# A change to a kernel

A Trainium2 kernel in raw Bass. Each change is traced through the code before it is run; then its result is given, and at the end why.

## The inputs

The reference program's inputs, by name, type and shape:

~~~text
x: float32 [16, 128, 256]
ctx_1024: float32 [16, 128, 256]
L0_attn_Q_w: float32 [16, 256, 64]
L0_attn_Q_b: float32 [16, 64]
L0_attn_K_w: float32 [16, 256, 64]
L0_attn_K_b: float32 [16, 64]
L0_attn_V_w: float32 [16, 256, 64]
L0_attn_V_b: float32 [16, 64]
L0_attn_O_w: float32 [16, 64, 256]
L0_attn_O_b: float32 [256]
L0_xattn_Wq: float32 [256, 1024]
L0_xattn_Wkv: float32 [256, 2048]
L0_xattn_Wout: float32 [1024, 256]
L0_xattn_bout: float32 [256]
L0_ffn_gate_w: float32 [8, 256]
L0_ffn_up_w: float32 [8, 256, 256]
L0_ffn_up_b: float32 [8, 256]
L0_ffn_down_w: float32 [8, 256, 256]
L0_ffn_down_b: float32 [8, 256]
L0_ffn_sh_up_w: float32 [256, 256]
L0_ffn_sh_up_b: float32 [256]
L0_ffn_sh_down_w: float32 [256, 256]
L0_ffn_sh_down_b: float32 [256]
~~~

## The kernel

This version passes the check below. Parts that the changes do not touch are left out, as marked.

~~~python
from contextlib import ExitStack
import concourse.bass as bass
from concourse import mybir
F32 = mybir.dt.float32
F32R = mybir.dt.float32r
U32 = mybir.dt.uint32
I32 = mybir.dt.int32
ALU = mybir.AluOpType
ACT = mybir.ActivationFunctionType
AX = mybir.AxisListType
P = 128
SEQS, S, D = 16, 128, 256
HEADS, DH = 16, 64
TOK = SEQS * S
KT = D // P
GROUP = 512
G = TOK // GROUP
GT = GROUP // P
QUADS = HEADS // 4
UNITS = QUADS * G
SLOTS = 2 * UNITS
SPQ = 2 * G
QW = 4 * DH
NX = 9
NE = 8
SCALE = DH ** -0.5
NEG = -1.0e30
EPS = 1e-5
ROOT_GUESS = float(0x5f3759df)
NEWTON = 3
INNER = HEADS * DH
IT = INNER // P
Q, K, V, O = range(4)
PARTS = (slice(Q, V), slice(V, O), slice(O, O + 1))
EPQ = NX // (QUADS - 1)
LAG = 2
CROSS, X2_TURN, ROUTE = 3, 5, 6
FRONT_STEPS = 22
BODY_STEPS = 47
FRONT, LAST, BOTH = slice(0, 1), slice(1, 2), slice(0, 2)
HALVES = 2 * NX - 1
def slices(i, n):
    return slice(i * n, (i + 1) * n)
def decoder_program(nc, x, x_t, ctx_t_in, w_quads, w_cross, w_experts, w_gate, col_bias, row_bias, down_bias,
                    out):
    st = ExitStack()
    with st:
        def sb(name, shape, dt=F32):
            return st.enter_context(nc.sbuf_tensor(name, shape, dt))
        def sem(name):
            return st.enter_context(nc.semaphore(name))
        xt_hi = sb("xt_hi", [P, KT, TOK], F32R)
        xt_lo = sb("xt_lo", [P, KT, TOK], F32R)
        xacc = sb("xacc", [P, TOK // P, D])
        w_raw = sb("w_raw", [P, 4, KT, QW])
        w_hi = sb("w_hi", [P, 4, KT, QW], F32R)
        w_lo = sb("w_lo", [P, 4, KT, QW], F32R)
        qkv = sb("qkv", [P, 12 * GROUP])
        probs = sb("probs", [P, 2, 2, GROUP])
        probs_t = sb("probs_t", [P, 2, GROUP])
        ot_hi = sb("ot_hi", [P, 2, GROUP], F32R)
        ot_lo = sb("ot_lo", [P, 2, GROUP], F32R)
# ... lines 63 to 69 left out
        cols = sb("cols", [P, 2 * IT + IT + 2 * NX])
        bcast = sb("bcast", [P, 2 * D])
        down_b = sb("down_b", [NX, D])
        ident = sb("ident", [P, P])
# ... lines 74 to 104 left out
        w_flat = w_raw[:, :, :, :].rearrange("p a k n -> p (a k n)")
        x1 = w_flat[:, 0:2 * GROUP].rearrange("p (t n) -> p t n", t=GT)
        ctx_t = w_flat[:, 2 * GROUP:4 * GROUP].rearrange("p (k n) -> p k n", k=KT)
        x2 = qkv[:, 0:2 * GROUP].rearrange("p (t n) -> p t n", t=GT)
        x2_t = qkv[:, 4 * GROUP:6 * GROUP].rearrange("p (k n) -> p k n", k=KT)
        yacc = qkv[:, 2 * GROUP:4 * GROUP].rearrange("p (t n) -> p t n", t=GT)
        hid = [probs[:, b, :, :] for b in range(2)]
        yout = probs_t[:, :, :].rearrange("p a n -> p (a n)").rearrange("p (t n) -> p t n", t=GT)
        hid_hi = [w_hi[:, 0:2, :, :].rearrange("p a k n -> p a (k n)"), ot_hi[:, :, :]]
        hid_lo = [w_lo[:, 0:2, :, :].rearrange("p a k n -> p a (k n)"), ot_lo[:, :, :]]
        bank = [st.enter_context(nc.psum_tensor(f"bank{i}", [P, GROUP], F32)) for i in range(8)]
        sc_bank = bank[0:2]
        tr_bank = bank[2:4]
        pv_bank = bank[4]
        pj_bank = bank[5:7]
# ... lines 120 to 127 left out
        in_cols, in_bcast, in_small, in_cross = sem("in_cols"), sem("in_bcast"), sem("in_small"), sem("in_cross")
        in_raw = [sem("in_raw_qk"), sem("in_raw_v"), sem("in_raw_o")]
        in_ex = [sem("in_up"), sem("in_down")]
        in_ctx, out_done = sem("in_ctx"), sem("out_done")
        consts_ready = sem("consts_ready")
        pool_step, pool_half = sem("pool_step"), sem("pool_half")
        xt_hi_ready, xt_ready, x_ready = sem("xt_hi_ready"), sem("xt_ready"), sem("x_ready")
        wvo_step, wvo_ready = sem("wvo_step"), sem("wvo_ready")
        w_split = [sem("w_split_qk"), sem("w_split_v"), sem("w_split_o")]
        ex_split = [sem("up_split"), sem("down_split")]
        proj_qk, proj_v, proj_o = sem("proj_qk"), sem("proj_v"), sem("proj_o")
        qk_ready, v_ready, o_added = sem("qk_ready"), sem("v_ready"), sem("o_added")
        scores, masked, exped = sem("scores"), sem("masked"), sem("exped")
        rsum_ready, probs_ready = sem("rsum_ready"), sem("probs_ready")
        transposed, pt_a, pt_b = sem("transposed"), sem("pt_a"), sem("pt_b")
        pv_done, ot_hi_ready, ot_ready = sem("pv_done"), sem("ot_hi_ready"), sem("ot_ready")
        dve_step = sem("dve_step")
        var_ready, rstd_ready, root_step = sem("var_ready"), sem("rstd_ready"), sem("root_step")
        cross_done, cross_used = sem("cross_done"), sem("cross_used")
        x2_ready, x2_tp, x2_t_ready, x2_split = sem("x2_ready"), sem("x2_tp"), sem("x2_t_ready"), sem("x2_split")
        x2_hi_ready = sem("x2_hi_ready")
        logit_done, shift_ready, exp_ready, comb_ready = (sem("logit_done"), sem("shift_ready"),
                                                          sem("exp_ready"), sem("comb_ready"))
        comb_tp, comb_t_ready = sem("comb_tp"), sem("comb_t_ready")
        bias_done, bias_used = sem("bias_done"), sem("bias_used")
        up_done, silu_done, hid_hi_done, hid_ready = sem("up_done"), sem("silu_done"), sem("hid_hi_done"), sem("hid_ready")
        hid_last_ready = sem("hid_last_ready")
        down_done, down_used, y_ready = sem("down_done"), sem("down_used"), sem("y_ready")
        block = st.enter_context(nc.Block())
        def wait_apart(eng, semaphore, value, *more):
            pairs = [(semaphore, value), *zip(more[::2], more[1::2])]
            pairs = [(s, v if isinstance(v, int) else eng.to_reg(v)) for s, v in pairs]
            eng.wait_ge(consts_ready, 3)
            if eng is nc.scalar:
                eng.wait_ge(in_cols, 16)
            for s, v in pairs:
                eng.wait_ge(s, v)
        def v_bias(s):
            return cols[:, bass.ds(s.qo2 * 2 + (2 * IT + s.pp), 1)]
        def three(pe, o, a_hi, a_lo, b_hi, b_lo, first, last):
            pe.matmul(o, a_hi, b_hi, start=first, stop=False)
            pe.matmul(o, a_hi, b_lo, start=False, stop=False)
            return pe.matmul(o, a_lo, b_hi, start=False, stop=last)
        def inverse_root(eng, which, step):
            v, r, q = var_eps[:, which, :], rstd[:, which, :], root_sq[:, which, :]
            step(eng.tensor_scalar(v, mv[:, which, :, 1], EPS, None, ALU.add))
            step(eng.tensor_scalar(r.bitcast(I32), v.bitcast(I32), -0.5, ROOT_GUESS, ALU.mult, ALU.add))
            for _ in range(NEWTON):
                step(eng.tensor_tensor(q, r, r, ALU.mult))
                step(eng.tensor_tensor(q, q, v, ALU.mult))
                step(eng.tensor_scalar(q, q, -0.5, 1.5, ALU.mult, ALU.add))
                step(eng.tensor_tensor(r, r, q, ALU.mult))
        class Slot:
            def __init__(s, t, pl):
                s.t, s.pl = t, pl
                s.static = t * SPQ + pl if isinstance(t, int) else None
                s.first = 0 if s.static is None else s.static
                s.par = pl % 2
                s.pp = pl % 2
                s.g = (pl // 2) % G
                s.ub = (pl // 2) % 2
                full = s.static is None
                p = s.static
                s.front = full or p < SLOTS
                s.back = full or 1 <= p <= SLOTS
                s.evac_o = full or 2 <= p <= SLOTS + 1
                s.proj = full or p // 2 + 1 < UNITS
                s.oproj = s.pp == 1 and (full or p >= 3)
                s.gn = (pl // 2 + 1) % G
                s.qn = t + (pl // 2 + 1) // G
                s.qo2 = t + (pl // 2 - 1) // G
                s.go = (pl // 2 - 1) % G
                s.qo = t + (pl // 2 - 1) // G
                s.one_bank = s.static is not None and s.static >= SLOTS - 1
            def n(s, per_slot, c):
                return s.t * (SPQ * per_slot) + (s.pl * per_slot + c)
            def u(s, per_unit, c):
                return s.t * (G * per_unit) + (s.pl // 2 * per_unit + c)
        def all_slots(eng, emit, behind={}):
            for p in range(3):
                emit(Slot(0, p))
                behind.get(p, lambda: None)()
            with eng.Fori(0, QUADS - 1) as t:
                for pl in range(3, 3 + SPQ):
                    emit(Slot(t, pl))
            for pl in range(3, SPQ + 2):
                emit(Slot(QUADS - 1, pl))
                behind.get((QUADS - 1) * SPQ + pl, lambda: None)()
        @block.sync
        def _(sp):
            def load_xt(b):
                src = x_t[:, slices(b, GROUP)].rearrange("(k p) n -> p k n", p=P)
                sp.dma_start(xt_raw[b], src).then_inc(in_xt[b], 16)
# ... lines 221 to 247 left out
            def load_ctx(g):
                src = ctx_t_in[:, bass.ds(g * GROUP, GROUP)].rearrange("(k p) n -> p k n", p=P)
                sp.dma_start(ctx_t, src).then_inc(in_ctx, 16)
            def store(g):
                if isinstance(g, int):
                    for half in range(2):
                        sp.wait_ge(y_ready, g + 1 + half)
                        dst = out[g * GROUP + half * 2 * P:g * GROUP + (half + 1) * 2 * P, :]
                        sp.dma_start(dst.rearrange("(t p) d -> p t d", p=P), yout[:, 2 * half:2 * half + 2, :]
                                     ).then_inc(out_done, 16)
                    return
                sp.wait_ge(y_ready, g + 1)
                dst = out[bass.ds(g * GROUP, GROUP), :].rearrange("(t p) d -> p t d", p=P)
                sp.dma_start(dst, yout).then_inc(out_done, 16)
# ... lines 262 to 271 left out
        def _(pool):
            nc.gpsimd.memset(ident[:, :], 0.0).then_inc(pool_step, 1)
            nc.gpsimd.memset(mask[:, :], 0.0).then_inc(pool_step, 1)
            pool.wait_ge(pool_step, 2)
            nc.gpsimd.affine_select(out=ident[:, :], in_=ident[:, :], compare_op=ALU.not_equal, fill=1.0, base=0,
                                    pattern=[[-1, P]], channel_multiplier=1).then_inc(consts_ready, 1)
            nc.gpsimd.affine_select(out=mask[:, :], in_=mask[:, :], compare_op=ALU.is_ge, fill=NEG, base=0,
                                    pattern=[[-1, P]], channel_multiplier=1).then_inc(consts_ready, 1)
            nc.gpsimd.iota(iota8[:, :, :], pattern=[[0, GT], [1, NE]], base=0, channel_multiplier=0,
                           allow_small_or_imprecise_dtypes=True).then_inc(consts_ready, 1)
            pool.wait_ge(in_bcast, 16)
            for b in range(G):
                tile = xacc[:, slices(b, GT), :]
                pool.wait_ge(in_x[b], 16)
                nc.gpsimd.tensor_tensor(tile, tile, bcast[:, 0:D].unsqueeze(1).to_broadcast([P, GT, D]), ALU.add
                                        ).then_inc(x_ready, 1)
            def split(hi, lo, raw, half, done):
                nc.gpsimd.tensor_copy(hi, raw).then_inc(half, 1)
                pool.wait_ge(half, done[1])
                nc.gpsimd.tensor_tensor(lo, raw, hi.bitcast(F32), ALU.subtract).then_inc(done[0], 1)
            steps_per_quad = len(PARTS) + 2 * EPQ
            def split_part(t, i, step):
                wait_apart(pool, in_raw[i], t * 16, (proj_qk, proj_v, proj_o)[i], t * (G * (4, 2, 2)[i]))
                part = PARTS[i]
                split(w_hi[:, part, :, :], w_lo[:, part, :, :], w_raw[:, part, :, :], pool_half,
                      (w_split[i], (t - 1) * steps_per_quad + step))
            with pool.Fori(1, QUADS) as t:
                split_part(t, 0, 1)
                split_part(t, 1, 2)
                for e3 in range(EPQ):
                    for i, (hi, lo) in enumerate(((up_hi, up_lo), (down_hi, down_lo))):
                        e = t * EPQ + (e3 - EPQ)
                        wait_apart(pool, in_ex[i], e * 16 + 16)
                        split(hi[:, bass.ds(e, 1), :].rearrange("p e n -> p (e n)"),
                              lo[:, bass.ds(e, 1), :].rearrange("p e n -> p (e n)"), ex_raw[:, i, :], pool_half,
                              (ex_split[i], (t - 1) * steps_per_quad + (2 * e3 + i + 3)))
                split_part(t, 2, steps_per_quad)
            def x2_lo(g):
                cols_g = bass.ds(g * GROUP, GROUP)
                for k in range(KT):
                    pool.wait_ge(x2_hi_ready, g * 2 + (k + 1))
                    pool.wait_ge(x2_t_ready, g * 2 + (k + 1))
                    nc.gpsimd.tensor_tensor(xt_lo[:, k, cols_g], x2_t[:, k, :], xt_hi[:, k, cols_g].bitcast(F32),
                                            ALU.subtract).then_inc(x2_split, 1)
            def hidden_lo(g, front):
                for e in range(NX):
                    for m in range(2 if e < NX - 1 else 1):
                        pool.wait_ge(hid_hi_done, g * (2 * NX) + (2 * e + m + 1))
                        nc.gpsimd.tensor_tensor(hid_lo[e % 2][:, m, :], hid[e % 2][:, m, :],
                                                hid_hi[e % 2][:, m, :].bitcast(F32), ALU.subtract).then_inc(hid_ready, 1)
                    if front and e == X2_TURN:
                        x2_lo(g + 1)
            roots = 2 + 4 * NEWTON
            done = 0
            def root_wait(ins):
                nonlocal done
                done += 1
                ins.then_inc(rstd_ready if done % roots == 0 else root_step, 1)
                if done % roots != 0:
                    pool.wait_ge(root_step, done - done // roots)
            for i in range(2):
                pool.wait_ge(var_ready, i + 1)
                inverse_root(nc.gpsimd, FRONT, root_wait)
            x2_lo(0)
            hidden_lo(0, True)
            with pool.Fori(1, G - 1) as g:
                hidden_lo(g, True)
            hidden_lo(G - 1, False)
        @block.tensor
        def _(pe):
            def project_qk(part, pair, g, o):
                for k in range(KT):
                    mm = three(pe, o, w_hi[:, part, k, slices(pair, P)], w_lo[:, part, k, slices(pair, P)],
                               xt_hi[:, k, slices(g, GROUP)], xt_lo[:, k, slices(g, GROUP)], k == 0, k == KT - 1)
                mm.then_inc(proj_qk, 1)
            def project_v(half, g, o):
                for j in range(2):
                    tok = slices(g * GT + half * 2 + j, P)
                    for k in range(KT):
                        mm = three(pe, o[:, slices(j, QW)], xt_hi[:, k, tok], xt_lo[:, k, tok],
                                   w_hi[:, V, k, :], w_lo[:, V, k, :], k == 0, k == KT - 1)
                mm.then_inc(proj_v, 1)
            def project_o(half, o):
                for j in range(2):
                    tok = slices(half * 2 + j, P)
                    for k in range(KT):
                        mm = three(pe, o[:, slices(j, D)], ot_hi[:, k, tok], ot_lo[:, k, tok],
                                   w_hi[:, O, k, :], w_lo[:, O, k, :], k == 0, k == KT - 1)
                mm.then_inc(proj_o, 1)
# ... lines 361 to 373 left out
            def cross_weights(r):
                pe.wait_ge(in_cross, 16 * (r + 1))
                for i in range(2):
                    for m in range(KT):
                        mm = pe.matmul(bank[7][:, slices(m, D)], ex_raw[:, 0, i * D + m * P:i * D + (m + 1) * P],
                                       ex_raw[:, 1, slices(i, D)], start=(r == 0 and i == 0 and m == 0),
                                       stop=(r == G - 1 and i == 1), skip_group_check=True)
                mm.then_inc(wvo_step, 1)
            def slot(s):
# ... lines 383 to 413 left out
                def score(h):
                    if h == 0:
                        pe.wait_ge(qk_ready, s.u(4, 4))
                    if s.first > 0 or s.static is None:
                        pe.wait_ge(masked, s.n(8, -4 + 4 * h))
                    for j in range(GT):
                        rows_h = slices(h, DH)
                        mm = pe.matmul(sc_bank[h][:, slices(j, P)], qt[s.ub][rows_h, s.pp, slices(j, P)],
                                       kt[s.ub][rows_h, s.pp, slices(j, P)], start=True, stop=True)
                    mm.then_inc(scores, 1)
                def turn(h):
                    pe.wait_ge(probs_ready, s.n(2, h - 1))
                    if s.static is None or s.static >= 2:
                        pe.wait_ge((pt_a, pt_b)[h], s.n(1, -1))
                    for j in range(GT):
                        mm = pe.transpose(tr_bank[h][:, slices(j, P)], probs[:, 1 - s.par, h, slices(j, P)], ident[:, :])
                    mm.then_inc(transposed, 1)
# ... lines 431 to 444 left out
                if s.back:
                    pe.wait_ge(pt_a, s.n(1, 0))
                    pe.wait_ge(pt_b, s.n(1, 0))
                    pe.wait_ge(v_ready, s.u(2, 2 if s.pp == 1 else 0))
                    if s.static is None or s.static >= 2:
                        pe.wait_ge(ot_ready, s.n(1, -1))
# ... lines 451 to 457 left out
                fill(3)
            def cross(g, half):
                if half == 0:
                    pe.wait_ge(in_ctx, g * 16 + 16)
                    pe.wait_ge(wvo_ready, 1)
                if isinstance(g, int) and g == 0:
                    o = fr_bank[1]
                    if half == 1:
                        pe.wait_ge(cross_used, 1)
                else:
                    o = fr_bank[half]
                    pe.wait_ge(bias_used, g * 2)
                for j in range(2):
                    for k in range(KT):
                        mm = pe.matmul(o[:, slices(j, D)], ctx_t[:, k, slices(2 * half + j, P)], wvo[:, k, :],
                                       start=(k == 0), stop=(k == KT - 1))
                mm.then_inc(cross_done, 1)
            def x2_turn(g):
                pe.wait_ge(x2_ready, g + 1)
                if isinstance(g, int) and g == 0:
                    pe.wait_ge(o_added, 2 * UNITS - 4)
                for k in range(KT):
                    for j in range(GT):
                        mm = pe.transpose(fr_bank[k][:, slices(j, P)], x2[:, j, slices(k, P)], ident[:, :])
                mm.then_inc(x2_tp, 1)
            def route(g):
                pe.wait_ge(x2_t_ready, g * 2 + 2)
                pe.wait_ge(x2_hi_ready, g * 2 + 2)
                for j in range(GT):
                    for k in range(KT):
                        mm = pe.matmul(fr_bank[0][:, slices(j, NE)], x2_t[:, k, slices(j, P)], gate[:, k, :],
                                       start=(k == 0), stop=(k == KT - 1))
                mm.then_inc(logit_done, 1)
            def comb_turn(g):
                pe.wait_ge(comb_ready, g + 1)
                for j in range(GT):
                    mm = pe.matmul(fr_bank[1][0:NX, slices(j, P)], comb[:, j, :], ident[:, :], start=True, stop=True)
                mm.then_inc(comb_tp, 1)
            def bias(g):
                pe.wait_ge(comb_t_ready, g + 1)
                for j in range(GT):
                    mm = pe.matmul(fr_bank[j // 2][:, slices(j % 2, D)], comb_t[:, slices(j, P)], down_b[:, :],
                                   start=True, stop=True)
                    if j % 2 == 1:
                        mm.then_inc(bias_done, 1)
            def up(g, e):
                if e == 0:
                    pe.wait_ge(x2_split, g * 2 + 2)
                if isinstance(g, int) and g == 0 and e < 2:
                    if e == 0:
                        pe.wait_ge(masked, 8 * SLOTS)
                        pe.wait_ge(ex_split[0], NX)
                        pe.wait_ge(ex_split[1], NX)
                    else:
                        pe.wait_ge(pt_a, SLOTS)
                        pe.wait_ge(pt_b, SLOTS)
                else:
                    before = {0: 0, 1: -1}.get(e, e - 1)
                    pe.wait_ge(silu_done, g * (2 * NX) + 2 * before)
                for m in range(2):
                    for k in range(KT):
                        c = slice(k * D + m * P, k * D + (m + 1) * P)
                        cols_g = bass.ds(g * GROUP, GROUP)
                        mm = three(pe, up_bank[e % 2][m][:, :], up_hi[:, e, c], up_lo[:, e, c],
                                   xt_hi[:, k, cols_g], xt_lo[:, k, cols_g], k == 0, k == KT - 1)
                    mm.then_inc(up_done, 1)
            def down(g, e):
# ... lines 525 to 527 left out
                for half in range(2):
                    if isinstance(g, int) and g == 0 and e == 0:
                        if half == 0:
                            pe.wait_ge(ot_ready, SLOTS)
                        else:
                            pe.wait_ge(o_added, 2 * UNITS)
                    else:
                        pe.wait_ge(down_used, g * (2 * NX) + (2 * e - 1 + half))
                    for j in (2 * half, 2 * half + 1):
# ... lines 537 to 541 left out
            def ffn_and_front(g, front, started=0):
                for e in range(NX + LAG):
                    if started <= e < NX:
                        up(g, e)
                    if e == 1:
                        comb_turn(g)
                    if e == 2:
                        bias(g)
                    if e >= LAG:
                        down(g, e - LAG)
                    if front and e == CROSS:
                        cross(g + 1, 0)
                        cross(g + 1, 1)
                    if front and e == X2_TURN:
                        x2_turn(g + 1)
                    if front and e == ROUTE:
                        route(g + 1)
            pe.wait_ge(in_small, 32)
            cross_weights(0)
            all_slots(pe, slot, {0: lambda: cross_weights(1), 1: lambda: cross_weights(2),
                                 2: lambda: cross_weights(3),
                                 27: lambda: cross(0, 0), 28: lambda: cross(0, 1), 30: lambda: x2_turn(0),
                                 32: lambda: up(0, 1)})
            ffn_and_front(0, True, started=2)
            with pe.Fori(1, G - 1) as g:
                ffn_and_front(g, True)
            ffn_and_front(G - 1, False)
        @block.scalar
        def _(act):
            act.wait_ge(table_ready, 1)
            nc.scalar.activation(root_sq[:, 0, :], root_sq[:, 0, :], ACT.Exp)
            act.dma_start(cols[:, :], col_bias).then_inc(in_cols, 16)
            act.dma_start(down_b[:, :], down_bias).then_inc(in_small, 16)
            act.dma_start(gate[:, :, :], w_gate).then_inc(in_small, 16)
            def split_xt(b):
                act.wait_ge(in_xt[b], 16)
                nc.scalar.activation(xt_hi[:, :, slices(b, GROUP)], xt_raw[b], ACT.Copy).then_inc(xt_hi_ready, 1)
            for k in range(KT):
                act.wait_ge(in_xt0[k], 16)
                nc.scalar.activation(xt_hi[:, k, 0:GROUP], xt_raw[0][:, k, :], ACT.Copy).then_inc(xt_hi_ready, 1)
            act.dma_start(bcast[:, :], row_bias.partition_broadcast(P)).then_inc(in_bcast, 16)
            def take_qk(f, g, quad, ub):
                dst = (qt, kt)[f // 2][ub][:, f % 2, :]
                b = cols[:, bass.ds(quad * 2 + ((f // 2) * IT + f % 2), 1)]
                nc.scalar.activation(dst, pj_bank[f % 2][:, :], ACT.Identity, bias=b).then_inc(qk_ready, 1)
            def take_wvo():
                act.wait_ge(wvo_step, G)
                nc.scalar.activation(wvo[:, :, :], bank[7][:, :].rearrange("p (k n) -> p k n", k=KT), ACT.Copy
                                     ).then_inc(wvo_ready, 1)
            def take_v(f, ub):
                nc.scalar.activation(vv[ub][:, 2 * f:2 * f + 2, :],
                                     pj_bank[f][:, :].rearrange("p (j n) -> p j n", j=2), ACT.Copy).then_inc(v_ready, 1)
            act.wait_ge(in_cols, 16)
            for f in range(4):
                act.wait_ge(proj_qk, f + 1)
                take_qk(f, 0, 0, 0)
                if f == 1:
                    split_xt(1)
            for f in range(2):
                act.wait_ge(proj_v, f + 1)
                take_v(f, 0)
            for b in range(2, G):
                split_xt(b)
            def slot(s):
                def take(f):
                    if s.pp == 0 and s.proj:
                        wait_apart(act, proj_qk, s.u(4, 4 + f + 1))
                        take_qk(f, s.gn, s.qn, 1 - s.ub)
                    if s.pp == 1 and f < 2 and s.proj:
                        act.wait_ge(proj_v, s.u(2, 2 + f + 1))
                        take_v(f, 1 - s.ub)
                def exps(h):
                    for j in range(GT):
                        act.wait_ge(masked, s.n(8, 4 * h + j + 1))
                        tile = probs[:, s.par, h, slices(j, P)]
                        nc.scalar.activation(tile, tile, ACT.Exp, scale=-1.0, bias=negmax[:, s.par, h, j:j + 1],
                                             accum_out=sums[:, s.par, h, j:j + 1]).then_inc(exped, 1)
                if s.evac_o:
                    waits = (pv_done, s.n(1, -1))
                    if s.pp == 0 and (s.static is None or s.static >= 4):
                        waits += (proj_o, s.u(2, -2))
                    wait_apart(act, *waits)
                    nc.scalar.activation(ot_hi[:, s.pp, :], pv_bank[:, :], ACT.Identity, bias=v_bias(s)
                                         ).then_inc(ot_hi_ready, 1)
                if s.front:
                    exps(0)
                take(0)
                if s.back:
                    act.wait_ge(transposed, s.n(2, 0))
                    nc.scalar.activation(probs_t[:, 1, :], tr_bank[1][:, :], ACT.Copy).then_inc(pt_b, 1)
                if s.front:
                    exps(1)
                take(1)
                take(2)
                take(3)
            def take_x2(g):
                act.wait_ge(x2_tp, g + 1)
                for k in range(KT):
                    nc.scalar.activation(xt_hi[:, k, bass.ds(g * GROUP, GROUP)], fr_bank[k][:, :], ACT.Copy
                                         ).then_inc(x2_hi_ready, 1)
                    nc.scalar.activation(x2_t[:, k, :], fr_bank[k][:, :], ACT.Copy).then_inc(x2_t_ready, 1)
            def route_exp(g):
                act.wait_ge(shift_ready, g + 1)
                nc.scalar.activation(expd[:, :, :], shifted[:, :, :], ACT.Exp).then_inc(exp_ready, 1)
            def take_comb(g):
                act.wait_ge(comb_tp, g + 1)
                nc.scalar.activation(comb_t[:, :], fr_bank[1][0:NX, :], ACT.Copy).then_inc(comb_t_ready, 1)
            def hidden(g, e):
                fresh = isinstance(g, int) and g == 0 and e < 2
                before = {0: 0, 1: -1}.get(e, e - 1)
                if not fresh:
                    act.wait_ge(hid_ready, g * HALVES + (2 * before if before >= 0 else -1))
                    if e == 0:
                        act.wait_ge(hid_last_ready, g)
                for m in range(2):
                    act.wait_ge(up_done, g * (2 * NX) + (2 * e + m + 1))
                    b = 3 * IT + 2 * e + m
                    nc.scalar.activation(hid[e % 2][:, m, :], up_bank[e % 2][m][:, :], ACT.Silu,
                                         bias=cols[:, b:b + 1]).then_inc(silu_done, 1)
                if not fresh:
                    act.wait_ge(down_done, g * (2 * NX) + 2 * before)
                elif e == 1:
                    act.wait_ge(proj_o, 2 * UNITS)
                for m in range(2):
                    act.wait_ge(silu_done, g * (2 * NX) + (2 * e + m + 1))
                    nc.scalar.activation(hid_hi[e % 2][:, m, :], hid[e % 2][:, m, :], ACT.Copy).then_inc(hid_hi_done, 1)
            def ffn_and_front(g, front, started=0):
                for e in range(started, NX):
                    hidden(g, e)
                    if e == 1:
                        take_comb(g)
                    if front and e == X2_TURN:
                        take_x2(g + 1)
                    if front and e == ROUTE:
                        route_exp(g + 1)
# ... lines 677 to 683 left out
        def _(dve):
# ... lines 685 to 687 left out
            def xt_low(b, k, count):
                dve.wait_ge(xt_hi_ready, count)
                hi = xt_hi[:, k, slices(b, GROUP)]
                return nc.vector.tensor_tensor(xt_lo[:, k, slices(b, GROUP)], xt_raw[b][:, k, :], hi.bitcast(F32),
                                               ALU.subtract)
            def split_xt(b):
                xt_low(b, slice(0, KT), KT + b).then_inc(xt_ready, 1)
            def split_part(part, done):
                dve.wait_ge(in_quad[part], 16)
                nc.vector.tensor_copy(w_hi[:, part, :, :], w_raw[:, part, :, :]).then_inc(dve_step, 1)
                dve.wait_ge(dve_step, 2 + part)
                nc.vector.tensor_tensor(w_lo[:, part, :, :], w_raw[:, part, :, :], w_hi[:, part, :, :].bitcast(F32),
                                        ALU.subtract).then_inc(done, 1)
# ... lines 701 to 710 left out
            def slot(s, inside={}):
                def mask_and_max(h):
                    wait_apart(dve, scores, s.n(2, h + 1))
                    for j in range(GT):
                        nc.vector.tensor_tensor_reduce(
                            probs[:, s.par, h, slices(j, P)], sc_bank[h][:, slices(j, P)], mask[:, :], -SCALE, 3.0e38,
                            ALU.add, ALU.min, negmax[:, s.par, h, j:j + 1]).then_inc(masked, 1)
                def normalise(h):
                    dve.wait_ge(exped, s.n(8, 4 * h + 4))
                    nc.vector.reciprocal(rsum[:, h, :], sums[:, s.par, h, :]).then_inc(rsum_ready, 1)
                    dve.wait_ge(rsum_ready, s.n(2, h + 1))
                    tile = probs[:, s.par, h, :].rearrange("p (j k) -> p j k", j=GT)
                    nc.vector.tensor_tensor(tile, tile, rsum[:, h, :].unsqueeze(2).to_broadcast([P, GT, P]), ALU.mult
                                            ).then_inc(probs_ready, 1)
                def add_o(half):
                    dve.wait_ge(proj_o, s.u(2, half - 1))
                    if half == 0 and s.static is None:
                        dve.wait_ge(x_ready, s.go + 1)
                    o = pj_bank[0 if s.one_bank else half]
                    tile = xacc[:, s.go * GT + 2 * half:s.go * GT + 2 * half + 2, :]
                    nc.vector.tensor_tensor(tile, o[:, :].rearrange("p (j n) -> p j n", j=2), tile,
                                            ALU.add).then_inc(o_added, 1)
                if s.evac_o:
                    dve.wait_ge(ot_hi_ready, s.n(1, -1))
                    nc.vector.scalar_tensor_tensor(out=ot_lo[:, s.pp, :], in0=pv_bank[:, :], scalar=v_bias(s),
                                                   in1=ot_hi[:, s.pp, :].bitcast(F32), op0=ALU.add,
                                                   op1=ALU.subtract).then_inc(ot_ready, 1)
                if s.front:
                    mask_and_max(0)
                if s.back:
                    dve.wait_ge(transposed, s.n(2, -1))
                    nc.vector.tensor_copy(probs_t[:, 0, :], tr_bank[0][:, :]).then_inc(pt_a, 1)
                if s.front:
                    normalise(0)
                    mask_and_max(1)
                inside.get(s.static, lambda: None)()
                if s.oproj:
                    add_o(0)
                if s.front:
                    normalise(1)
                if s.oproj:
                    add_o(1)
            class Chain:
                per_body = BODY_STEPS
                c, g = 1 + (O + 1), 0
                def step(s, ins, wait=lambda eng, semaphore, value: eng.wait_ge(semaphore, value)):
                    s.c += 1
                    ins.then_inc(dve_step, 1)
                    wait(dve, dve_step, s.g * s.per_body + s.c)
            ch = Chain()
            def moments(sources):
                for which, src in sources:
                    for j in range(GT):
                        last = nc.vector.bn_stats(stats[:, which, j, :], src(j))
                ch.step(last, wait_apart)
                for which, src in sources:
                    for j in range(GT):
                        last = nc.vector.bn_aggr(mv[:, which, j, :], stats[:, which, j, :])
                return last
            def statistics(sources):
                ch.step(moments(sources), wait_apart)
                inverse_root(nc.vector, slice(sources[0][0], sources[-1][0] + 1), ch.step)
            def apply(src, dst, which, tiles=range(GT)):
                for j in tiles:
                    last = nc.vector.tensor_scalar(dst[:, j, :], src(j), mv[:, which, j, 0:1],
                                                   rstd[:, which, j:j + 1], ALU.subtract, ALU.mult)
                return last
            def tile_of(g):
                def src(j):
                    return xacc[:, bass.ds(g * GT + j, 1), :].rearrange("p t n -> p (t n)")
                return src
            def of_y(j):
                return yacc[:, j, :]
            def of_x1(j):
                return x1[:, j, :]
            def open_stats(g, front):
                sources = [(0, tile_of(g + 1))] if front else []
                first = isinstance(g, int) and g == 0
                if not first:
                    dve.wait_ge(down_used, g * (2 * NX))
                    sources.append((1, of_y))
                statistics(sources)
                if not first:
                    dve.wait_ge(out_done, g * 16)
                    apply(of_y, yout, 1).then_inc(y_ready, 1)
            def norm1(g):
                ch.step(apply(tile_of(g), x1, 0))
            def add_bout():
                ch.step(nc.vector.tensor_tensor(x1, x1, bcast[:, D:2 * D].unsqueeze(1).to_broadcast([P, GT, D]),
                                                ALU.add))
            def add_cross(g, half):
                dve.wait_ge(cross_done, g * 2 + (half + 1))
                tile = x1[:, 2 * half:2 * half + 2, :]
                o = fr_bank[1 if isinstance(g, int) and g == 0 else half]
                nc.vector.tensor_tensor(tile, o[:, :].rearrange("p (j n) -> p j n", j=2), tile, ALU.add
                                        ).then_inc(cross_used, 1)
            def norm2_stats(g):
                dve.wait_ge(cross_used, g * 2 + 2)
                if isinstance(g, int) and g == 0:
                    moments([(0, of_x1)]).then_inc(var_ready, 1)
                else:
                    statistics([(0, of_x1)])
            def norm2(g):
                apply(of_x1, x2, 0).then_inc(x2_ready, 1)
            def best_two(g):
                dve.wait_ge(logit_done, g + 1)
                ch.step(nc.vector.tensor_copy(logits[:, :, :],
                                              fr_bank[0][:, 0:GT * NE].rearrange("p (j e) -> p j e", j=GT)),
                        wait_apart)
                for j in range(GT):
                    last = nc.vector.max(top8[:, j, :], logits[:, j, :])
                ch.step(last)
                top = top8[:, :, 0:1]
                nc.vector.tensor_tensor(shifted[:, :, 0:NE], logits[:, :, :], top.to_broadcast([P, GT, NE]), ALU.subtract)
                nc.vector.tensor_tensor(shifted[:, :, NE:NE + 2], top8[:, :, 0:2], top.to_broadcast([P, GT, 2]),
                                        ALU.subtract).then_inc(shift_ready, 1)
                for j in range(GT):
                    last = nc.vector.max_index(idx8[:, j, :], top8[:, j, :], logits[:, j, :])
                ch.step(last)
                ch.step(nc.vector.tensor_copy(idx2[:, :, :], idx8[:, :, 0:2]))
                for i in range(2):
                    last = nc.vector.tensor_tensor(hot[:, i, :, :], iota8[:, :, :],
                                                   idx2[:, :, i:i + 1].to_broadcast([P, GT, NE]), ALU.is_equal)
                ch.step(last)
            def weigh(g):
                dve.wait_ge(exp_ready, g + 1)
                ch.step(nc.vector.tensor_reduce(zsum[:, :], expd[:, :, 0:NE], AX.X, ALU.add))
                ch.step(nc.vector.reciprocal(rz[:, :], zsum[:, :]))
                ch.step(nc.vector.tensor_tensor(best[:, :, :], expd[:, :, NE:NE + 2],
                                                rz[:, :].unsqueeze(2).to_broadcast([P, GT, 2]), ALU.mult))
                ch.step(nc.vector.tensor_reduce(bsum[:, :], best[:, :, :], AX.X, ALU.add))
                ch.step(nc.vector.tensor_scalar(bsum[:, :], bsum[:, :], 1e-20, None, ALU.add))
                ch.step(nc.vector.reciprocal(rb[:, :], bsum[:, :]))
                ch.step(nc.vector.tensor_tensor(wbest[:, :, :], best[:, :, :],
                                                rb[:, :].unsqueeze(2).to_broadcast([P, GT, 2]), ALU.mult))
                for i in range(2):
                    last = nc.vector.tensor_tensor(hot[:, i, :, :], hot[:, i, :, :],
                                                   wbest[:, :, i:i + 1].to_broadcast([P, GT, NE]), ALU.mult)
                ch.step(last)
                nc.vector.tensor_tensor(comb[:, :, 0:NE], hot[:, 0, :, :], hot[:, 1, :, :], ALU.add
                                        ).then_inc(comb_ready, 1)
            def start_y(g):
                dve.wait_ge(comb_ready, g + 1)
                nc.vector.tensor_copy(comb_f[:, :, :], comb[:, :, :])
                if not (isinstance(g, int) and g == 0):
                    dve.wait_ge(y_ready, g)
                for half in range(2):
                    dve.wait_ge(bias_done, g * 2 + (half + 1))
                    nc.vector.tensor_tensor(yacc[:, 2 * half:2 * half + 2, :],
                                            fr_bank[half][:, :].rearrange("p (j n) -> p j n", j=2),
                                            x2[:, 2 * half:2 * half + 2, :], ALU.add).then_inc(bias_used, 1)
                dve.wait_ge(bias_used, g * 2 + 2)
            def add_expert(g, e, behind=lambda tiles: None):
                for half in range(2):
                    dve.wait_ge(down_done, g * (2 * NX) + (2 * e + half + 1))
                    if e > 0:
                        dve.wait_ge(down_used, g * (2 * NX) + (2 * e - 1 + half))
                    tiles = (2 * half, 2 * half + 1)
                    for j in tiles:
                        last = nc.vector.scalar_tensor_tensor(
                            out=yacc[:, j, :], in0=dn_bank[half][:, slices(j % 2, D)], scalar=comb_f[:, j, e:e + 1],
                            in1=yacc[:, j, :], op0=ALU.mult, op1=ALU.add)
                    last.then_inc(down_used, 1)
                    behind(tiles)
            def last_lo(g):
                e = NX - 1
                dve.wait_ge(hid_hi_done, (g + 1) * (2 * NX))
                nc.vector.tensor_tensor(hid_lo[e % 2][:, 1, :], hid[e % 2][:, 1, :],
                                        hid_hi[e % 2][:, 1, :].bitcast(F32), ALU.subtract).then_inc(hid_last_ready, 1)
            def finish():
                g = G - 1
                def stats_of(tiles):
                    dve.wait_ge(down_used, G * (2 * NX) - 1 + tiles[0] // 2)
                    for j in tiles:
                        last = nc.vector.bn_stats(stats[:, 1, j, :], of_y(j))
                    ch.step(last)
                add_expert(g, NX - 1, stats_of)
                for j in range(GT):
                    last = nc.vector.bn_aggr(mv[:, 1, j, :], stats[:, 1, j, :])
                ch.step(last)
                inverse_root(nc.vector, LAST, ch.step)
                dve.wait_ge(out_done, G * 16)
                for half in range(2):
                    apply(of_y, yout, 1, (2 * half, 2 * half + 1)).then_inc(y_ready, 1)
            def ffn_and_front(g, front):
                ch.g, ch.c = g, FRONT_STEPS
                open_stats(g, front)
                start_y(g)
                for e in range(NX if front else NX - 1):
                    add_expert(g, e)
                    if e == NX - 3:
                        last_lo(g)
                    if front and e == 0:
                        norm1(g + 1)
                        add_bout()
                    if front and e + LAG == CROSS:
                        add_cross(g + 1, 0)
                        add_cross(g + 1, 1)
                        norm2_stats(g + 1)
                    if front and e + LAG == CROSS + 1:
                        norm2(g + 1)
                    if front and e + LAG == ROUTE:
                        best_two(g + 1)
                    if front and e + LAG == ROUTE + 1:
                        weigh(g + 1)
                if front:
                    ch.c - FRONT_STEPS == BODY_STEPS or fail(ch.c - FRONT_STEPS)
                else:
                    finish()
            def fail(n):
                raise ValueError(f"{n} steps of VectorE per group")
            def norm1_stats0():
                dve.wait_ge(o_added, 2 * (UNITS - G + 1))
                moments([(0, tile_of(0))]).then_inc(var_ready, 1)
            def norm1_0():
                dve.wait_ge(rstd_ready, 1)
                norm1(0)
            def norm2_0():
                dve.wait_ge(rstd_ready, 2)
                norm2(0)
            inside = {28: norm1_0, 29: lambda: add_cross(0, 1), 30: norm2_0}
            all_slots(dve, lambda s: slot(s, inside),
                      {27: norm1_stats0, 28: lambda: (add_bout(), add_cross(0, 0)),
                       29: lambda: norm2_stats(0), 32: lambda: (best_two(0), weigh(0))})
            dve.wait_ge(o_added, 2 * UNITS)
            ch.c == FRONT_STEPS or fail(ch.c)
            ffn_and_front(0, True)
            with dve.Fori(1, G - 1) as g:
                ffn_and_front(g, True)
            ffn_and_front(G - 1, False)
def kernel(**inputs):
    import numpy as np
    import concourse.bacc as bacc
    from concourse.bass_utils import run_bass_kernel_spmd
    a = {k: np.asarray(v) for k, v in inputs.items()}
    def heads_in(w):
        return w.reshape(QUADS, 4, KT, P, DH).transpose(0, 3, 2, 1, 4).reshape(QUADS, P, KT, QW)
    w_o = a["L0_attn_O_w"].reshape(INNER, D)
    o_quads = w_o.reshape(QUADS, KT, P, D).transpose(0, 2, 1, 3)
    w_v_t = a["L0_xattn_Wkv"][:, INNER:].T
    w_out = a["L0_xattn_Wout"]
    up = np.concatenate([a["L0_ffn_up_w"], a["L0_ffn_sh_up_w"][None]])
    down = np.concatenate([a["L0_ffn_down_w"], a["L0_ffn_sh_down_w"][None]])
    up_b = np.concatenate([a["L0_ffn_up_b"], a["L0_ffn_sh_up_b"][None]])
    def by_partition(w):
        return w.reshape(NX, KT, P, D).transpose(0, 2, 1, 3).reshape(NX, P, KT * D)
    arrays = {
        "x": a["x"].reshape(TOK, D),
# ... lines 959 to 968 left out
        "row_bias": np.concatenate([a["L0_attn_O_b"], a["L0_xattn_bout"]]),
        "down_bias": np.concatenate([a["L0_ffn_down_b"], a["L0_ffn_sh_down_b"][None]]),
    }
    arrays = {k: np.ascontiguousarray(v) for k, v in arrays.items()}
    nc = bacc.Bacc("TRN2", target_bir_lowering=False, num_devices=1)
    aps = {k: nc.dram_tensor(f"in_{k}", v.shape, F32, kind="ExternalInput").ap() for k, v in arrays.items()}
    out = nc.dram_tensor("out_0", (TOK, D), F32, kind="ExternalOutput").ap()
# ... lines 976 to 979 left out
~~~

## The check

Each version is built for the chip and then run in the instruction-level simulator with its race detector on. The run must end, and the outputs must be finite and agree with the reference within bounds. A version can fail by a data race, a semaphore race, a deadlock, NaN or inf, wrong values, a read of memory that it has not written, or a refusal by the build. The simulator fills memory that was never written with NaN and refuses most reads of bytes that still belong to an earlier tile. The race detector takes semaphore waits and drains, with what follows from them, as order. Queue order serves between TensorE's matmuls and transposes, except in the row-tile case below; on another engine it does not order a compute instruction's write after an earlier compute instruction's read, whatever the distance. It also counts as data races, when nothing orders them, two engines on one PSUM bank and 32-partition quadrant, reads included; two matmuls from different row tiles of one tiling mode into one bank and quadrant; and two Pool instructions in which different Q7 cores both read or both write the same 16 partitions, the cores being counted from each operand's start partition. A wait on an engine's compute instruction covers its earlier compute instructions. Most reads of SBUF or PSUM bytes last written under another tensor's name are refused, padding included.

## Change 1, to the kernel above

~~~diff
--- before.py
+++ after.py
@@ -35,8 +35,8 @@
 EPQ = NX // (QUADS - 1)
 LAG = 2
 CROSS, X2_TURN, ROUTE = 3, 5, 6
-FRONT_STEPS = 22
-BODY_STEPS = 47
+FRONT_STEPS = 20
+BODY_STEPS = 41
 FRONT, LAST, BOTH = slice(0, 1), slice(1, 2), slice(0, 2)
 HALVES = 2 * NX - 1
 def slices(i, n):
@@ -143,6 +143,7 @@
         pv_done, ot_hi_ready, ot_ready = sem("pv_done"), sem("ot_hi_ready"), sem("ot_ready")
         dve_step = sem("dve_step")
         var_ready, rstd_ready, root_step = sem("var_ready"), sem("rstd_ready"), sem("root_step")
+        x1_ready, bout_added = sem("x1_ready"), sem("bout_added")
         cross_done, cross_used = sem("cross_done"), sem("cross_used")
         x2_ready, x2_tp, x2_t_ready, x2_split = sem("x2_ready"), sem("x2_tp"), sem("x2_t_ready"), sem("x2_split")
         x2_hi_ready = sem("x2_hi_ready")
@@ -174,9 +175,13 @@
             step(eng.tensor_scalar(r.bitcast(I32), v.bitcast(I32), -0.5, ROOT_GUESS, ALU.mult, ALU.add))
             for _ in range(NEWTON):
                 step(eng.tensor_tensor(q, r, r, ALU.mult))
-                step(eng.tensor_tensor(q, q, v, ALU.mult))
-                step(eng.tensor_scalar(q, q, -0.5, 1.5, ALU.mult, ALU.add))
-                step(eng.tensor_tensor(r, r, q, ALU.mult))
+                if eng is nc.vector:
+                    step(eng.scalar_tensor_tensor(out=q, in0=q, scalar=-0.5, in1=v, op0=ALU.mult, op1=ALU.mult))
+                    step(eng.scalar_tensor_tensor(out=r, in0=q, scalar=1.5, in1=r, op0=ALU.add, op1=ALU.mult))
+                else:
+                    step(eng.tensor_tensor(q, q, v, ALU.mult))
+                    step(eng.tensor_scalar(q, q, -0.5, 1.5, ALU.mult, ALU.add))
+                    step(eng.tensor_tensor(r, r, q, ALU.mult))
         class Slot:
             def __init__(s, t, pl):
                 s.t, s.pl = t, pl
@@ -198,6 +203,7 @@
                 s.qo2 = t + (pl // 2 - 1) // G
                 s.go = (pl // 2 - 1) % G
                 s.qo = t + (pl // 2 - 1) // G
+                s.act_turns = s.static is not None and s.static >= SLOTS - 2
                 s.one_bank = s.static is not None and s.static >= SLOTS - 1
             def n(s, per_slot, c):
                 return s.t * (SPQ * per_slot) + (s.pl * per_slot + c)
@@ -329,9 +335,13 @@
                 ins.then_inc(rstd_ready if done % roots == 0 else root_step, 1)
                 if done % roots != 0:
                     pool.wait_ge(root_step, done - done // roots)
-            for i in range(2):
-                pool.wait_ge(var_ready, i + 1)
-                inverse_root(nc.gpsimd, FRONT, root_wait)
+            pool.wait_ge(var_ready, 1)
+            inverse_root(nc.gpsimd, FRONT, root_wait)
+            pool.wait_ge(x1_ready, 1)
+            nc.gpsimd.tensor_tensor(x1, x1, bcast[:, D:2 * D].unsqueeze(1).to_broadcast([P, GT, D]), ALU.add
+                                    ).then_inc(bout_added, 1)
+            pool.wait_ge(var_ready, 2)
+            inverse_root(nc.gpsimd, FRONT, root_wait)
             x2_lo(0)
             hidden_lo(0, True)
             with pool.Fori(1, G - 1) as g:
@@ -560,7 +570,7 @@
             cross_weights(0)
             all_slots(pe, slot, {0: lambda: cross_weights(1), 1: lambda: cross_weights(2),
                                  2: lambda: cross_weights(3),
-                                 27: lambda: cross(0, 0), 28: lambda: cross(0, 1), 30: lambda: x2_turn(0),
+                                 27: lambda: cross(0, 0), 29: lambda: cross(0, 1), 30: lambda: x2_turn(0),
                                  32: lambda: up(0, 1)})
             ffn_and_front(0, True, started=2)
             with pe.Fori(1, G - 1) as g:
@@ -626,6 +636,9 @@
                 if s.front:
                     exps(0)
                 take(0)
+                if s.act_turns:
+                    act.wait_ge(transposed, s.n(2, -1))
+                    nc.scalar.activation(probs_t[:, 0, :], tr_bank[0][:, :], ACT.Copy).then_inc(pt_a, 1)
                 if s.back:
                     act.wait_ge(transposed, s.n(2, 0))
                     nc.scalar.activation(probs_t[:, 1, :], tr_bank[1][:, :], ACT.Copy).then_inc(pt_b, 1)
@@ -737,7 +750,7 @@
                                                    op1=ALU.subtract).then_inc(ot_ready, 1)
                 if s.front:
                     mask_and_max(0)
-                if s.back:
+                if s.back and not s.act_turns:
                     dve.wait_ge(transposed, s.n(2, -1))
                     nc.vector.tensor_copy(probs_t[:, 0, :], tr_bank[0][:, :]).then_inc(pt_a, 1)
                 if s.front:
@@ -794,7 +807,7 @@
                     dve.wait_ge(out_done, g * 16)
                     apply(of_y, yout, 1).then_inc(y_ready, 1)
             def norm1(g):
-                ch.step(apply(tile_of(g), x1, 0))
+                return apply(tile_of(g), x1, 0)
             def add_bout():
                 ch.step(nc.vector.tensor_tensor(x1, x1, bcast[:, D:2 * D].unsqueeze(1).to_broadcast([P, GT, D]),
                                                 ALU.add))
@@ -901,7 +914,7 @@
                     if e == NX - 3:
                         last_lo(g)
                     if front and e == 0:
-                        norm1(g + 1)
+                        ch.step(norm1(g + 1))
                         add_bout()
                     if front and e + LAG == CROSS:
                         add_cross(g + 1, 0)
@@ -924,14 +937,16 @@
                 moments([(0, tile_of(0))]).then_inc(var_ready, 1)
             def norm1_0():
                 dve.wait_ge(rstd_ready, 1)
-                norm1(0)
+                norm1(0).then_inc(x1_ready, 1)
+            def add_cross0():
+                dve.wait_ge(bout_added, 1)
+                add_cross(0, 0)
             def norm2_0():
                 dve.wait_ge(rstd_ready, 2)
                 norm2(0)
-            inside = {28: norm1_0, 29: lambda: add_cross(0, 1), 30: norm2_0}
+            inside = {28: norm1_0, 29: add_cross0, 30: norm2_0}
             all_slots(dve, lambda s: slot(s, inside),
-                      {27: norm1_stats0, 28: lambda: (add_bout(), add_cross(0, 0)),
-                       29: lambda: norm2_stats(0), 32: lambda: (best_two(0), weigh(0))})
+                      {27: norm1_stats0, 29: lambda: (add_cross(0, 1), norm2_stats(0)), 32: lambda: (best_two(0), weigh(0))})
             dve.wait_ge(o_added, 2 * UNITS)
             ch.c == FRONT_STEPS or fail(ch.c)
             ffn_and_front(0, True)
~~~

### Trace

1. Hunks in order.
- `FRONT_STEPS` 22 to 20 and `BODY_STEPS` 47 to 41: `dve_step` counts.
- New semaphores `x1_ready`, `bout_added`.
- `inverse_root`: on VectorE three steps per Newton pass instead of four; touches `root_sq`, `rstd`, `var_eps`.
- `Slot.act_turns`: static and `>= SLOTS - 2`.
- Pool: the two-trip root loop is unrolled, with the bias add on `x1` between.
- TensorE: `cross(0, 1)` moves from behind slot 28 to behind slot 29; `fr_bank[1]`.
- ScalarE slot: a copy from `tr_bank[0]` to `probs_t[:, 0, :]`, incrementing `pt_a`, under `s.act_turns`.
- VectorE slot: the same copy now under `s.back and not s.act_turns`.
- `norm1` returns its last instruction; the body wraps it in `ch.step`.
- VectorE front: `norm1_0` increments `x1_ready`; `add_cross0` runs inside slot 29; `add_cross(0, 1)` and `norm2_stats(0)` run behind 29.

2. Step counts. `c` starts at 1 + 4 = 5. The old front adds two `moments` steps, `norm1`, `add_bout`, 5 in `best_two` and 8 in `weigh`: 22. Without `norm1` and `add_bout` it is 20. The old body has two `statistics` calls of 2 + 14, plus 2, 5 and 8: 47. A VectorE root now takes 2 + 9 = 11 steps, so the body is 41. Both constants agree. `roots = 2 + 4 * NEWTON` serves Pool, whose branch keeps four steps per pass.

3. Arithmetic of the short Newton pass. First q = r*r, then q = (q * -0.5) * v, then r = (q + 1.5) * r. This is r(1.5 - 0.5 v r²), as before. Each step waits on `dve_step`, so the same-engine dependencies are closed. The operands are SBUF tensors and immediates.

4. Pool's add on `x1`. Does it see finished data? `norm1(0).then_inc(x1_ready, 1)` sits on the last `apply`, and a wait on it covers the earlier ones. `bcast` landed under `pool.wait_ge(in_bcast, 16)`. `add_cross0` waits `bout_added` 1 before VectorE rewrites the first half of `x1`; the second half follows that wait too. GpSimd touches only SBUF here, and the tensors keep their partitions. Closed by `dve.wait_ge(bout_added, 1)`.

5. Does `norm2_stats(0)` overwrite `mv` while `norm1` still reads it? `bout_added` follows `x1_ready`, which follows those reads. Pool rewrites `rstd` only after `var_ready` 2, later still. No hazard there.

6. Moved cross product. TensorE runs `cross(0, 0)` behind 27; VectorE consumes it inside slot 29 and raises `cross_used` to 1. Behind slot 29 TensorE waits `cross_used` 1, rewrites `fr_bank[1]`, and raises `cross_done` to 2. VectorE awaits 2 behind its slot 29. The inside call needs `scores` up to 60, from TensorE slot 29, which is ahead of the moved cross. No printed cycle. `norm2_stats` then waits `cross_used` 2, and `x2_turn(0)` behind 30 waits `x2_ready`, raised inside VectorE slot 30.

7. Two engines now increment `pt_a`. `UNITS` = 4 * 4 = 16 and `SLOTS` = 32. VectorE increments in slots 1 to 29, giving 29. ScalarE's increment in slot 30 waits `transposed` 59. That comes from `turn(0)` of slot 30, which first waits `pt_a >= s.n(1, -1)` = 29. So all 29 VectorE increments precede ScalarE's; there is no mixed wait. The earlier VectorE access to `tr_bank[0]` and `probs_t[:, 0, :]` is ordered through the same wait, and earlier TensorE reads of `probs_t` precede the transpose on its queue.

8. Run ScalarE's new block by slot. `s.n(2, -1)` is 2p - 1.
- Slot 30: waits 59, `pt_a` becomes 30.
- Slot 31: waits 61, `pt_a` becomes 31.
- Slot 32: waits 63, `pt_a` becomes 32.

Is there a slot 33? `for pl in range(3, SPQ + 2)` with `SPQ` = 8 gives pl 3 to 9, so with t = 3 the static numbers run 27 to 33. At 33, `s.back` (1 to 32) is false and `s.evac_o` (up to `SLOTS + 1`) is true. `s.act_turns` is true, since 33 >= 30, and ScalarE tests only `if s.act_turns:`. VectorE tests `s.back` as well, so the transferred copy has lost that condition.

9. The slot 33 wait is `transposed` >= 3*16 + 9*2 - 1 = 65. How high can `transposed` go? The call site of `turn` is left out. However, its first line is `pe.wait_ge(probs_ready, s.n(2, h - 1))`, which in slot 33 would be 65 for h = 0. `probs_ready` is raised by `normalise` twice in each front slot 0 to 31: 64 in all. A `turn` in slot 33 could therefore never run, and slots 1 to 32 give 64. No printed line raises `transposed` elsewhere; `x2_turn` raises `x2_tp`.

10. Does ScalarE really walk slot 33? Its calling line is left out, but `down(0, 0)` waits `ot_ready` 32. VectorE raises that in slots 2 to 33 behind `ot_hi_ready`, for which only ScalarE's slots 2 to 33 give 32. Slot 33 is needed. ScalarE gets past its `evac_o` copy there and then stops at 65.

11. Consequence. `hidden(0, 0)` comes later on ScalarE, so `silu_done` stays 0. TensorE's `up(0, 2)` needs `silu_done` 2, and `down`, the experts and the stores cannot finish. VectorE's `add_expert` waits for `down_done`. The stall holds on every schedule.

12. Weighing: the reduced steps, the Pool add, the moved cross and the shared `pt_a` all close on printed waits. The certain fault is ScalarE's wait for a 65th `transposed` increment when only 64 are produced. The forecast is a hang in ScalarE's slot 33, before any output is stored.

Verdict before the run: it deadlocks (chance of passing: 3 in 100).

### Result

The version deadlocked.

~~~text
DeadlockException: Deadlock detected!
simulate(): machine quiescent with 36 timeline(s) still parked — deadlock:
  core 0 I-2032: parked on SemWait { wait: SyncWait { sync_type: semaphore, id: 175, ant_name: Some("comb_t_ready"), wait_mode: sem_ge_imm, wait_value: Some(1), wait_reg: None }, receive_overhead_ns: 29 }
  core 0 I-4086: parked on SemWait { wait: SyncWait { sync_type: semaphore, id: 151, ant_name: Some("transposed"), wait_mode: sem_ge_imm, wait_value: Some(65), wait_reg: None }, receive_overhead_ns: 8 }
  core 0 I-412: parked on SemWait { wait: SyncWait { sync_type: semaphore, id: 180, ant_name: Some("hid_hi_done"), wait_mode: sem_ge_imm, wait_value: Some(3), wait_reg: None }, receive_overhead_ns: 35 }
[cut]
~~~

## Trying a fix

Steps 8 and 9 found this fault: I-4086, parked on `transposed` at 65, is ScalarE's slot 33 wait, beyond the 64 increments. `if s.act_turns:` lost `s.back`. The repair must restore that condition; the visible `comb_t_ready` and `hid_hi_done` waits follow, and the message is cut.

~~~diff
--- before.py
+++ after.py
@@ -637,5 +637,5 @@
                     exps(0)
                 take(0)
-                if s.act_turns:
+                if s.back and s.act_turns:
                     act.wait_ge(transposed, s.n(2, -1))
                     nc.scalar.activation(probs_t[:, 0, :], tr_bank[0][:, :], ACT.Copy).then_inc(pt_a, 1)
~~~

ScalarE now copies `tr_bank[0]` only in slots 30 to 32, waiting for `transposed` 59, 61 and 63, and `pt_a` ends at 29 + 3 = 32, as `up(0, 1)` requires. Slot 33 keeps only its attention output work. The remaining risk is a race or wrong value later on, for instance in the moved cross product's bank or the 41-step body, that the stall hid. The printed waits close both, so a pass is likely. Chance of passing: 90 in 100.

The patched version passed the check.

The pass confirms the cause. Adding `s.back` cures the fault: the impossible wait is gone, with nothing of the change given up. Nothing was run on a chip, and no hunk was tested alone. The forecast's "The printed waits close both" says too much for the moved cross product: the definition of `fr_bank` is left out, so its bank was guessed there. The same bound could also be put in the definition of `Slot.act_turns`, as `SLOTS - 2 <= s.static <= SLOTS`.

## Why change 1 failed

The rule comes from the code: a wait for more increments than the program makes never ends, whatever the schedule. Before the change the VectorE copy stood under `if s.back:`, which kept it and its wait out of the last drain slot. A chip would likely hang too, since the Trainium skill on debugging hangs names unsatisfiable semaphore waits as a cause (not run).

The trace in hindsight. Steps 8 and 9 decided it by count.

Step 11 is false in "`hidden(0, 0)` comes later on ScalarE, so `silu_done` stays 0". Pool's `hidden_lo` waits in order and is parked on `hid_hi_done` 3, so it had passed 2; both increments come from `hidden(0, 0)`, which therefore ran and raised `silu_done` to 2. The wait of `up(0, 2)` was thus met, and TensorE's parked wait is `comb_t_ready` 1, in `bias(0)`.

Steps 9 and 10 met left-out call sites and argued round them from printed counts. The first result settles both: ScalarE walks slot 33, and the 65th increment never comes. The pass of the patched version supports the closures in steps 2 to 7.

To carry over. When a guarded block moves to another engine under a new flag, evaluate that flag in every slot outside the old guard's range, the drain slots included, and compare the highest value it waits for with the total number of increments.
